# A change to a kernel

A Trainium2 kernel in raw Bass. Each change is traced through the code before it is run; then its result is given, and at the end why.

## The inputs

From the reference program:

~~~python
kernel_name = 'mk_adaln_d2_jaxref_r8_d1f6f8'
~~~

The reference program's inputs, by name, type and shape:

~~~text
L0_attn_x: float32 [16, 512, 128]
L0_attn_in_proj_w: float32 [128, 512]
L0_attn_conv_w: float32 [4, 1, 256]
L0_attn_conv_b: float32 [256]
L0_attn_x_proj_w: float32 [256, 48]
L0_attn_dt_proj_w: float32 [16, 256]
L0_attn_dt_proj_b: float32 [256]
L0_attn_A_log: float32 [256, 16]
L0_attn_D: float32 [256]
L0_attn_out_proj_w: float32 [256, 128]
L0_ffn_gate_w: float32 [8, 128]
L0_ffn_w1: float32 [8, 128, 512]
L0_ffn_b1: float32 [8, 512]
L0_ffn_w2: float32 [8, 512, 128]
L0_ffn_b2: float32 [8, 128]
L0_c: float32 [16, 128]
L0_wmod: float32 [128, 768]
L1_attn_Wq: float32 [128, 16, 64]
L1_attn_Wk: float32 [128, 16, 64]
L1_attn_Wv: float32 [128, 16, 64]
L1_attn_Wo: float32 [16, 64, 128]
L1_attn_proj: float32 [64, 64]
L1_attn_W1: float32 [128, 512]
L1_attn_b1: float32 [512]
L1_attn_W2: float32 [512, 128]
L1_attn_b2: float32 [128]
L1_attn_ln1_g: float32 [128]
L1_attn_ln1_b: float32 [128]
L1_attn_ln2_g: float32 [128]
L1_attn_ln2_b: float32 [128]
L1_ffn_gate_w: float32 [16, 128]
L1_ffn_w1: float32 [16, 64, 128]
L1_ffn_w2: float32 [16, 128, 64]
L1_ffn_sfc1: float32 [256, 128]
L1_ffn_sfc2: float32 [256, 128]
L1_ffn_sfc3: float32 [128, 256]
L1_c: float32 [16, 128]
L1_wmod: float32 [128, 768]
~~~

## The kernel

This version passes the check below. Parts that the changes do not touch are left out, as marked.

~~~python
from contextlib import ExitStack
import concourse.bass as bass
from concourse import mybir
F32 = mybir.dt.float32
F32R = mybir.dt.float32r
BF16 = mybir.dt.bfloat16
U32 = mybir.dt.uint32
ALU = mybir.AluOpType
ACT = mybir.ActivationFunctionType
AX = mybir.AxisListType
RMAX = bass.bass_isa.ReduceOp.max
P = 128
NB, T, D = 16, 512, 128
# ... lines 14 to 16 left out
NS = 16
# ... lines 18 to 21 left out
FC = FF // P
# ... lines 23 to 29 left out
EPS_MOD = 1e-5
EPS_ENC = 1e-6
# ... lines 32 to 41 left out
KEEP, KEEP_N = columns([("ident", P), ("iota", E1), ("wv", HD)])
ONCE, ONCE_N = columns([("wmod0", 6 * D), ("wmod1", 6 * D), ("c0", NB), ("c1", NB),
                        ("wkT", HD), ("wqT", HD), ("proj", P)])
ONE, ONE_N = columns([("inw", 2 * DI), ("convw", G * TAPS), ("convb", G), ("xw", G * P), ("dtw", DI),
                      ("dtb", G), ("alog", G * NS), ("dskip", G), ("outw", G * D), ("gate", E0),
                      ("b1", E0 * FC), ("w2", E0 * FF), ("b2", J * D), ("wk", HD)])
TWO, TWO_N = columns([("wq", HD), ("mw1", E1 * HE), ("s1", SC * P), ("s2", SC * P), ("w1", FF),
                      ("wo", HD), ("b1", FC), ("w2", FF), ("b2", T),
# ... lines 50 to 57 left out
class Chain:
    def __init__(self, eng, signal):
        self.eng, self.step_of, self.n, self.batch = eng, signal, 0, None
    def begin(self, batch):
        assert self.n in (0, self.step_of.per), (self.n, self.step_of.per)
        self.n, self.batch = 0, batch
# ... lines 64 to 67 left out
class Norm:
    def __init__(self, sb, sig, name, eps, xh=None):
# ... lines 70 to 75 left out
        self.sums, self.stats, self.veps, self.rstd, self.xhat, self.turned, self.out = (
            sig(name + "_" + n, 1) for n in ("sums", "stats", "veps", "rstd", "xhat", "turned", "out"))
def hold(eng, passed):
    eng.sem_inc(passed, 1)
def norm_dve(dve, ln, src, it, passed):
    norm_stats(dve, ln, src, it, passed)
    norm_apply(dve, ln, src, it)
def norm_stats(dve, ln, src, it, passed):
    dve.wait_ge(*ln.xhat(it, 0))
    for j in range(J):
        last = dve.bn_stats(ln.st[:, j, :], src[:, j, :])
    last.then_inc(ln.sums.sem, 1)
    dve.wait_ge(*ln.sums(it, 1))
    hold(dve, passed)
    for j in range(J):
        last = dve.bn_aggr(ln.mv[:, j, :], ln.st[:, j, :])
    last.then_inc(ln.stats.sem, 1)
def norm_apply(dve, ln, src, it):
    dve.wait_ge(*ln.rstd(it, 1))
    for j in range(J):
        last = dve.tensor_scalar(ln.xh[:, j, :], src[:, j, :], ln.mv[:, j, 0:1], ln.rs[:, j:j + 1],
                                 ALU.subtract, ALU.mult)
    last.then_inc(ln.xhat.sem, 1)
def norm_pool(pool, ln, half, it, passed):
    pool.wait_ge(*ln.stats(it, 1))
    hold(pool, passed)
# ... lines 102 to 104 left out
def norm_pe(pe, ln, ps, ident, it):
    pe.wait_ge(*ln.xhat(it, 1))
    for j in range(J):
        last = pe.transpose(ps[:, j * P:(j + 1) * P], ln.xh[:, j, :], ident)
    last.then_inc(ln.turned.sem, 1)
# ... lines 110 to 117 left out
def adaln_depth2(nc, x, keep, once, one, up1, two, pick16, pickd, out):
    ctx = ExitStack()
    with ctx:
# ... lines 121 to 143 left out
        ident, iota, wv = (keep_sb[:, KEEP[n][0]:KEEP[n][0] + KEEP[n][1]] for n in ("ident", "iota", "wv"))
# ... lines 145 to 154 left out
        with ExitStack() as part:
# ... lines 156 to 165 left out
            w_in, c_ready, fold, mods, gates, chain_s, gr_ready, gr_out, done_s, setup_dve = (
                sem(n) for n in ("setup_in", "c_ready", "folded", "mods", "gates", "gate_chain", "gate_rows_ready",
                                 "gate_rows_out", "folds_kept", "setup_dve"))
            with nc.Block() as block:
# ... lines 170 to 193 left out
                def _(pe):
# ... lines 195 to 213 left out
                    last.then_inc(gates, 1)
                @block.vector
                def _(dve):
# ... lines 217 to 222 left out
                    dve.wait_ge(gates, 1)
# ... lines 224 to 234 left out
        with ExitStack() as part:
# ... lines 236 to 248 left out
            w2 = V1("w2").rearrange("p (e f d) -> p e f d", e=E0, f=FC)
# ... lines 250 to 291 left out
            hid = sb("hid", [P, 2, FC, T])
            b2s = sb("b2s", [P, J, D])
            facc = sb("facc", [P, J, D])
            x2 = sb("x2", [P, J, D])
# ... lines 296 to 307 left out
            w_in, a_exp, a_neg, init, passed, w_high, w_low = (
# ... lines 309 to 322 left out
            (logits, lshift, lexp, gw, gturn, gT_ok, b2ps, b2_ok, up, hid_ok, down, taken, fsum, fgate, x2_ok,
             chainB) = (sig(n, p) for n, p in (
                 ("logits", 1), ("lshift", 1), ("lexp", 1), ("gw", 1), ("gturn", 1), ("gT_ok", 1), ("b2ps", 1),
                 ("b2_ok", 1), ("up", E0 * FC), ("hid_ok", E0 * FC), ("down", E0), ("taken", E0), ("fsum", 1),
# ... lines 327 to 333 left out
            SLOTS = NS + 1
# ... lines 335 to 342 left out
            TAKES = {slot + 1: e for slot, e in DOWNS.items() if slot + 1 < SLOTS}
# ... lines 344 to 348 left out
            ring += [f"up{n}" for n in range(8, 24)] + ["gates", "up24", "up25", "b2"]
            ring += [f"up{n}" for n in range(26, 32)] + ["ks0", "ks1", "g0", "g1"]
            freed = {"oproj": (BEF, ao_ok, 1), "turn3": (YES, L3.out, 1), "back3": (YES, h3n_ok, 1),
                     "turn2": (BEF, L2.out, 1), "gates": (BEF, gT_ok, 1), "b2": (BEF, b2_ok, 1)}
            freed.update({f"k{m}": (YES, ssum, m + 1) for m in range(2 * J)})
            freed.update({f"up{n}": (BEF, hid_ok, n + 1) for n in range(E0 * FC)})
# ... lines 355 to 360 left out
            freed.update({"logits": (BEF, lshift, 1), "turn1": (NXT, L1.out, 1), "xdbl": (NXT, s_rem, 1)})
# ... lines 362 to 366 left out
            uses[7] = ["logits", "z0", "z1", "turn1", "x0", "x1", "xdbl", "dt0", "dt1"]
# ... lines 368 to 393 left out
            with nc.Block() as block:
                @block.sync
                def _(sp):
# ... lines 397 to 399 left out
                    def step(s):
# ... lines 401 to 404 left out
                        if y is not None:
                            sp.wait_ge(*x2_ok(y, 1))
                            sp.dma_start(x2_dram[y], x2[:, :, :].rearrange("p j d -> p (j d)"))\
# ... lines 408 to 423 left out
                def _(act):
# ... lines 425 to 431 left out
                    def modulate1(n):
                        act.wait_ge(*L1.turned(n, 1))
# ... lines 434 to 492 left out
                    def modulate2(b):
                        act.wait_ge(*L2.turned(b, 1))
# ... lines 495 to 503 left out
                    def keep_gates(b):
                        act.wait_ge(*gturn(b, 1))
                        act.wait_ge(*b2ps(b, 0))
                        act.activation(gT[:, :], bank1("gates")[:, 0:P], ACT.Copy).then_inc(gT_ok.sem, 1)
# ... lines 508 to 512 left out
                    def relu(n, b):
                        e, f = divmod(n, FC)
# ... lines 515 to 518 left out
                    def modulate3(y):
                        act.wait_ge(*L3.turned(y, 1))
# ... lines 521 to 562 left out
                    def step(s):
                        y, b, a, n = roles(s)
                        for slot in range(SLOTS):
# ... lines 566 to 580 left out
                            if b is not None:
                                for q in UPS_PRE.get(slot, ()):
# ... lines 583 to 588 left out
                            if y is not None:
                                for m in KEYS_POST.get(slot, ())[:1]:
# ... lines 591 to 593 left out
                            if b is not None:
                                if slot == 3:
                                    modulate2(b)
                                for q in UPS_POST.get(slot, ()):
                                    relu(q, b)
                            if y is not None:
                                for m in KEYS_POST.get(slot, ())[1:]:
# ... lines 601 to 628 left out
                def _(pool):
# ... lines 630 to 642 left out
                    def largest_key(y):
                        pool.wait_ge(*call(y, 1))
                        pool.wait_ge(*mxr(y, 0))
                        hold(pool, passed)
                        pool.tensor_scalar(mxrun[:, :], mxrun[:, :], cb[:, 0:1], None, ALU.max).then_inc(mxr.sem, 1)
                        pool.wait_ge(*kv_out(y, 0))
                        hold(pool, passed)
                        pool.tensor_copy(Gs[:, HD + PR:], cb[:, :]).then_inc(kvc.sem, 1)
                    def step(s):
                        y, b, a, n = roles(s)
                        for slot in range(SLOTS):
# ... lines 654 to 657 left out
                            if b is not None and slot == 3:
                                norm_pool(pool, L2, half, b, passed)
                            if n is not None and slot == 6:
                                norm_pool(pool, L1, half, n, passed)
# ... lines 662 to 665 left out
                        if b is not None:
                            norm_pool(pool, L3, half, b, passed)
                    sweep(pool, step)
                @block.tensor
                def _(pe):
                    pe.wait_ge(w_in, 48)
                    pe.wait_ge(w_low, E0)
                    def turn1(n, s):
                        free1(pe, "turn1", s)
                        norm_pe(pe, L1, banks[bank_of["turn1"]], ident, n)
# ... lines 676 to 715 left out
                    def turn2(b, s):
                        free1(pe, "turn2", s)
                        norm_pe(pe, L2, banks[bank_of["turn2"]], ident, b)
                    def gate_logits(b, s):
                        free1(pe, "logits", s)
                        pe.wait_ge(*L2.out(b, 1))
                        for j in range(J):
                            last = pe.matmul(bank1("logits")[:, j * E0:(j + 1) * E0], hT2[:, j * P:(j + 1) * P],
                                             gatew, start=True, stop=True)
                        last.then_inc(logits.sem, 1)
                    def turn_gates(b, s):
                        pe.wait_ge(*gw(b, 1))
                        free1(pe, "gates", s)
                        pe.transpose(bank1("gates")[:, 0:P], gp[:, :, :].rearrange("p j e -> p (j e)"),
                                     ident).then_inc(gturn.sem, 1)
# ... lines 731 to 734 left out
                    def ups(n, b, s):
                        if n == 0:
                            pe.wait_ge(*h2_low(b, 1))
                        e, f = divmod(n, FC)
# ... lines 739 to 743 left out
                    def downs(e, b, s):
                        pe.wait_ge(*hid_ok(b, FC * (e + 1)))
                        free1(pe, f"down{e}", s)
                        for j in range(J):
                            for f in range(FC):
                                last = pe.matmul(bank1(f"down{e}")[:, j * D:(j + 1) * D],
                                                 hid[:, e % 2, f, j * P:(j + 1) * P], w2[:, e, f, :],
                                                 start=(f == 0), stop=(f == FC - 1))
                        last.then_inc(down.sem, 1)
                    def turn3(y, s):
                        free1(pe, "turn3", s)
                        norm_pe(pe, L3, banks[bank_of["turn3"]], ident, y)
                    def back3(y, s):
                        free1(pe, "back3", s)
                        pe.wait_ge(*L3.out(y, 1))
                        for j in range(J):
                            last = pe.transpose(bank1("back3")[:, j * D:(j + 1) * D], hT3[:, j * P:(j + 1) * P], ident)
# ... lines 761 to 769 left out
                    def largest(y, s):
                        pe.wait_ge(*bmx_ok(y, 1))
                        free1(pe, "largest", s)
                        pe.matmul(bank1("largest")[:, 0:P], bmx[:, 0:1].to_broadcast([P, P]), ident,
# ... lines 774 to 797 left out
                    def step(s):
                        y, b, a, n = roles(s)
                        for slot in range(SLOTS):
# ... lines 801 to 805 left out
                            if b is not None:
# ... lines 807 to 810 left out
                                for q in UPS_PRE.get(slot, ()):
# ... lines 812 to 825 left out
                            if y is not None:
                                for m in KEYS_POST.get(slot, ())[:1]:
# ... lines 828 to 830 left out
                            if b is not None:
                                if slot == 3:
                                    turn2(b, s)
                                for q in UPS_POST.get(slot, ()):
                                    ups(q, b, s)
                            if y is not None:
                                for m in KEYS_POST.get(slot, ())[1:]:
# ... lines 838 to 860 left out
                def _(dve):
# ... lines 862 to 931 left out
                    def first_residual(b, a):
# ... lines 933 to 935 left out
                        if a is not None:
                            dve.wait_ge(*L1.turned(a, 1))
# ... lines 938 to 943 left out
                        norm_stats(dve, L2, x1, b, passed)
                    def choose(b):
                        dve.wait_ge(*logits(b, 1))
                        dve.wait_ge(*taken(b, 0))
                        lg = bank1("logits")[:, 0:J * E0].rearrange("p (j e) -> p j e", j=J)
                        hold(dve, passed)
                        for j in range(J):
                            last = dve.max(m8[:, j, :], lg[:, j, :])
                        cB.step(last)
                        hold(dve, passed)
                        for j in range(J):
                            last = dve.max_index(idx[:, j, :], m8[:, j, :], lg[:, j, :])
                        cB.step(last)
                        dve.wait_ge(*gw(b, 0))
                        cB.step(dve.tensor_tensor(oh[:, :, :], mid(iota[:, 0:E0], J),
                                                  idx[:, :, 0:1].to_broadcast([P, J, E0]), ALU.is_equal))
                        dve.wait_ge(*lexp(b, 0))
                        dve.tensor_tensor(lm[:, :, :], lg, m8[:, :, 0:1].to_broadcast([P, J, E0]),
                                          ALU.subtract).then_inc(lshift.sem, 1)
                    def gates(b):
                        dve.wait_ge(*lexp(b, 1))
                        dve.wait_ge(*fsum(b, 0))
                        cB.step(dve.tensor_reduce(esum[:, :], ex[:, :, :], AX.X, ALU.add))
                        cB.step(dve.reciprocal(erec[:, :], esum[:, :]))
                        dve.wait_ge(*gturn(b, 0))
                        dve.tensor_tensor(gp[:, :, 0:E0], oh[:, :, :], inner(erec[:, :], E0),
                                          ALU.mult).then_inc(gw.sem, 1)
                    def take(e, b):
# ... lines 972 to 974 left out
                        hold(dve, passed)
# ... lines 976 to 978 left out
                    def second_residual(b):
# ... lines 980 to 992 left out
                        dve.tensor_tensor(x2[:, :, :], x1[:, :, :], facc[:, :, :], ALU.add).then_inc(x2_ok.sem, 1)
                        dve.wait_ge(*x2_ok(b, 1))
                        norm_stats(dve, L3, x2, b, passed)
# ... lines 996 to 1017 left out
                    def step(s):
                        y, b, a, n = roles(s)
                        cA.begin(n)
                        cB.begin(b)
                        cK.begin(y)
                        for slot in range(SLOTS):
# ... lines 1024 to 1026 left out
                            if y is not None:
                                if slot == 2:
                                    dve.wait_ge(*L3.turned(y, 0))
                                    norm_apply(dve, L3, x2, y)
                                for m in TILES.get(slot, ()):
                                    key_tile(m, y)
                            if b is not None:
                                if slot == 2:
                                    gated(b)
                                if slot == 3:
                                    norm_apply(dve, L2, x1, b)
# ... lines 1038 to 1044 left out
                            if n is not None:
                                if slot == 6:
                                    dve.wait_ge(*x_in(n, 16))
                                    norm_stats(dve, L1, xs, n, passed)
                                if slot == 7:
                                    if b is not None:
                                        dve.wait_ge(*L2.turned(b, 1))
                                    norm_apply(dve, L1, xs, n)
# ... lines 1053 to 1063 left out
                            if b is not None:
# ... lines 1065 to 1068 left out
                                if slot == 4:
                                    choose(b)
                                if slot == 12:
                                    gates(b)
# ... lines 1073 to 1082 left out
        sweep_two(nc, ctx, sem, sig, sbuf, banks, pair, ident, iota, wv, pq_dram, modc, ones, half, mxrun, nmx, two, pickd,
                  gate_rows, x2_dram, h3_dram, kv_dram, out_v)
def sweep_two(nc, ctx, sem, sig, sbuf, banks, pair, ident, iota, wv, pq_dram, modc, ones, half, mxrun, nmx, two, pickd,
              gate_rows, x2_dram, h3_dram, kv_dram, out_v):
    with ExitStack() as part:
# ... lines 1088 to 1094 left out
        w2 = V2("w2").rearrange("p (f d) -> p f d", f=FC)
# ... lines 1096 to 1127 left out
        x2 = sb("x2s", [P, J, D])
        gab = sb("gab", [P, D])
        gab2 = sb("gab2", [P, D])
        nb1 = sb("nb1", [P, FC])
# ... lines 1132 to 1135 left out
        hE = sb("hE", [P, FC, T])
        t6 = sb("t6", [P, J, D])
        x3 = sb("x3", [P, J, D])
        hT4 = sb("hT4", [P, T])
        h4h = sb("h4h", [P, T], F32R)
        h4l = sb("h4l", [P, T], F32R)
# ... lines 1142 to 1151 left out
        dT = sb("dT", [3 * 32, T], BF16)
# ... lines 1153 to 1160 left out
        w_in, init, nmx_ok, passed, w_high, w_low = (
# ... lines 1162 to 1164 left out
        L5, L6, L7 = (Norm(sb, sig, n, e) for n, e in (("n5", EPS_ENC), ("n6", EPS_ENC), ("n7", EPS_MOD)))
# ... lines 1166 to 1171 left out
        hsum_ok, h3_high, h3_low, o1_high, o1_low, h4_high, h4_low, d_mid, d_rem, d_remb, d_low = (
            sig(n, 1) for n in ("hsum_ok", "h3_high", "h3_low", "o1_high", "o1_low", "h4_high", "h4_low", "d_mid", "d_rem",
                                "d_remb", "d_low"))
        (w1ps, vb_ok, ee_ok, he, w2ps, gg_ok, t6a, t6b, x3_ok, x3_kept, lg_ok, gidx, gd_ok, gex_ok, disp_ok, dtp, dT_ok,
         xps, yps, th_ok, sl_ok, hm_ok, mo, fin, ob_ok, chainD) = (sig(n, p) for n, p in (
             ("w1ps", FC), ("vb_ok", FC), ("ee_ok", FC), ("he", FC), ("w2ps", 1), ("gg_ok", 1), ("t6a", 1),
             ("t6b", 1), ("x3_ok", 1), ("x3_kept", 1), ("lg_ok", 1), ("gidx", 1), ("gd_ok", 1), ("gex_ok", 1), ("disp_ok", 1),
             ("dtp", 1), ("dT_ok", 1), ("xps", NX), ("yps", NX), ("th_ok", NX), ("sl_ok", NX), ("hm_ok", NX),
             ("mo", 1), ("fin", 1), ("ob_ok", 1), ("chainD", 8)))
# ... lines 1181 to 1193 stand in the diff
            if at_slot(slot, 1) is not None:
                orderC += [(f"t{slot - 1}", ATT, qT_ok, slot)]
            if at_slot(slot, 3) is not None:
# ... lines 1197 to 1211 stand in the diff
            return s + off if 0 <= s + off < NB else None
        def make_ring(order, first, size):
            place = {name: n for n, (name, _, _, _) in enumerate(order)}
            def bank(name):
                return banks[first + place[name] % size]
            def free(pe, name, s):
                at = place[name]
# ... lines 1219 to 1227 left out
        bankC, freeC = make_ring(orderC, 0, 2)
        bankD, freeD = make_ring(orderD, 5, 2)
        def roles(s):
            return tuple(batch_at(s, off) for off in (ATT, FEED, MOE, KEYS))
# ... lines 1232 to 1238 left out
        with nc.Block() as block:
            @block.sync
            def _(sp):
# ... lines 1242 to 1249 left out
                def load_feed(d):
# ... lines 1251 to 1253 left out
                    sp.wait_ge(*L7.xhat(d, 0))
                    sp.dma_start(x2[:, :, :].rearrange("p j d -> p (j d)"), x2_dram[d]).then_inc(x2_in.sem, 16)
# ... lines 1256 to 1279 left out
            def _(act):
# ... lines 1281 to 1315 left out
                def first_norm(d):
                    act.wait_ge(*L5.turned(d, 1))
                    act.wait_ge(*w2ps(d, 0))
                    act.activation(o1T[:, :], bankD("turn5")[:, :], ACT.Identity, scale=g1, bias=be1)\
                       .then_inc(L5.out.sem, 1)
                    act.wait_ge(*L5.out(d, 1))
                    act.activation(o1h[:, :], o1T[:, :], ACT.Copy).then_inc(o1_high.sem, 1)
                def elu(f, d):
                    act.wait_ge(*w1ps(d, f + 1))
                    act.wait_ge(*he(d, f - 1 if f >= 2 else 0))
                    act.activation(vb[:, f % 2, :], bankD(f"w{f}")[:, :], ACT.Identity, bias=b1c[:, f:f + 1])
                    act.activation(ee[:, f % 2, :], bankD(f"w{f}")[:, :], ACT.Relu, scale=-1.0,
                                   bias=nb1[:, f:f + 1]).then_inc(vb_ok.sem, 1)
                    act.wait_ge(*vb_ok(d, f + 1))
                    act.activation(ee[:, f % 2, :], ee[:, f % 2, :], ACT.Exp, scale=-1.0).then_inc(ee_ok.sem, 1)
# ... lines 1331 to 1336 stand in the diff
                    act.wait_ge(*L7.out(d, 1))
                    act.wait_ge(*h4_low(d, 0))
                    act.wait_ge(*xps(d, 0))
                    act.wait_ge(*yps(d, 0))
                    act.activation(h4h[:, :], hT4[:, :], ACT.Copy).then_inc(h4_high.sem, 1)
                def gates(e):
                    act.wait_ge(*gd_ok(e, 1))
                    act.activation(gex[:, :], gd[:, :], ACT.Exp).then_inc(gex_ok.sem, 1)
                def keep_dispatch(e):
                    act.wait_ge(*dtp(e, 1))
                    act.wait_ge(*yps(e, 0))
                    act.wait_ge(*d_low(e, 0))
                    act.activation(dT[:, :], bankD("dT")[0:96, :], ACT.Copy)
                    act.activation(dR[:, :], bankD("dT")[0:96, :], ACT.Copy).then_inc(dT_ok.sem, 1)
                def round_dispatch(d):
                    act.wait_ge(*d_rem(d, 1))
                    act.activation(dRb[64:96, :], dR[64:96, :], ACT.Copy).then_inc(d_remb.sem, 1)
                def tanh(q, d):
                    act.wait_ge(*xps(d, q + 1))
                    act.wait_ge(*sl_ok(d, q - 1 if q >= 2 else 0))
                    act.activation(th[:, q % 2, :], bankD(f"x{q}")[:, :], ACT.Tanh, scale=0.5)\
                       .then_inc(th_ok.sem, 1)
                def step(s):
                    c, d, e, n = roles(s)
                    for slot in range(SLOTS):
                        if n is not None and slot == HALVES:
# ... lines 1363 to 1390 stand in the diff
            @block.gpsimd
            def _(pool):
                pool.memset(kvb[:, :, :], 0.0).then_inc(init, 1)
                pool.memset(disp[:, :, :, :], 0.0).then_inc(init, 1)
                pool.tensor_scalar(nmx[:, :], mxrun[:, :], -1.0, None, ALU.mult).then_inc(nmx_ok, 1)
                pool.wait_ge(w_in, 48)
                pool.tensor_scalar(nb1[:, :], b1c, -1.0, None, ALU.mult).then_inc(nmx_ok, 1)
                def step(s):
                    c, d, e, n = roles(s)
                    if d is not None:
                        pool.wait_ge(*gab_in(d, 16))
                        pool.wait_ge(*x3_ok(d, 0))
# ... lines 1403 to 1406 left out
                        pool.tensor_tensor(x2[:, :, :], x2[:, :, :], mid(gbe[:, :], J), ALU.add).then_inc(t6b.sem, 1)
                        norm_pool(pool, L6, half, d, passed)
# ... lines 1409 to 1412 left out
                        pool.tensor_tensor(x2[:, :, :], x2[:, :, :], t6[:, :, :], ALU.add).then_inc(x3_ok.sem, 1)
                        norm_pool(pool, L7, half, d, passed)
                    if c is not None:
                        norm_pool(pool, L5, half, c, passed)
# ... lines 1417 to 1421 left out
                    if d is not None:
                        pool.wait_ge(*x3_ok(d, 1))
                        pool.wait_ge(*ob_ok(d, 0))
                        hold(pool, passed)
                        pool.tensor_copy(x3[:, :, :], x2[:, :, :]).then_inc(x3_kept.sem, 1)
                sweep(pool, step)
            @block.tensor
            def _(pe):
# ... lines 1430 to 1452 left out
                def residual(c):
                    pe.wait_ge(*L5.xhat(c, 0))
                    for j in range(J):
                        pe.matmul(banks[4][:, j * D:(j + 1) * D], h3[:, j * P:(j + 1) * P], ident,
                                  start=(j == 0), stop=False, skip_group_check=True)
                def turn_features(m, c, s_at):
                    freeC(pe, f"t{m}", s_at)
                    pe.wait_ge(*qe(c, m + 1))
                    for k in range(4):
                        last = pe.transpose(bankC(f"t{m}")[:, k * P:(k + 1) * P],
                                            uq[:, m % 2, k * P:(k + 1) * P], ident)
# ... lines 1464 to 1474 left out
                def turn_quotient(m, c, s_at):
                    freeC(pe, f"a{m}", s_at)
                    pe.wait_ge(*at_ok(c, m + 1))
                    for k in range(4):
                        last = pe.transpose(bankC(f"a{m}")[:, k * P:(k + 1) * P],
                                            at[:, m % 2, k * P:(k + 1) * P], ident)
# ... lines 1481 to 1489 left out
                def feed_first(f, d, s_at):
                    if f == 0:
                        pe.wait_ge(*o1_low(d, 1))
                    freeD(pe, f"w{f}", s_at)
                    split_product(pe, bankD(f"w{f}"), halves("w1", f * P, P), (o1h[:, :], o1l[:, :]))\
                        .then_inc(w1ps.sem, 1)
                def feed_second(f, d, moe):
                    if f == 0:
                        if moe is not None:
                            pe.wait_ge(*fin(moe, 0))
                        pe.matmul(banks[7][:, :], ones[0:1, :], b2r[0:1, :], start=True, stop=False,
                                  skip_group_check=True)
                        for j in range(J):
                            pe.matmul(banks[7][:, j * D:(j + 1) * D], o1T[:, j * P:(j + 1) * P], ident,
                                      start=False, stop=False, skip_group_check=True)
                    pe.wait_ge(*he(d, f + 1))
                    for j in range(J):
                        last = pe.matmul(banks[7][:, j * D:(j + 1) * D], hE[:, f, j * P:(j + 1) * P],
                                         w2[:, f, :], start=False, stop=(f == FC - 1), skip_group_check=True)
                    if f == FC - 1:
                        last.then_inc(w2ps.sem, 1)
                def logits(d, s_at):
                    freeD(pe, "lg", s_at)
                    pe.wait_ge(*L7.out(d, 1))
                    for j in range(J):
                        last = pe.matmul(bankD("lg")[:, j * E1:(j + 1) * E1], hT4[:, j * P:(j + 1) * P], gatew,
                                         start=True, stop=True)
                    last.then_inc(lg_ok.sem, 1)
                def turn_dispatch(d, s_at):
                    freeD(pe, "dT", s_at)
                    pe.wait_ge(*disp_ok(d, 1))
                    for j in range(J):
                        last = pe.transpose(bankD("dT")[0:96, j * P:(j + 1) * P],
                                            disp[:, j, :, :].rearrange("p k e -> p (k e)"), ident)
                    last.then_inc(dtp.sem, 1)
                def hidden(q, d, s_at):
                    w = halves("s1", q * P, P) if q < SC else halves("mw1", (q - SC) * P, P)
                    if q == 0:
                        pe.wait_ge(*h4_low(d, 1))
                    freeD(pe, f"x{q}", s_at)
                    split_product(pe, bankD(f"x{q}"), w, (h4h[:, :], h4l[:, :])).then_inc(xps.sem, 1)
                def factor(q, d, s_at):
                    freeD(pe, f"y{q}", s_at)
                    if q < SC:
                        last = split_product(pe, bankD(f"y{q}"), halves("s2", q * P, P), (h4h[:, :], h4l[:, :]))
                    else:
                        pe.wait_ge(*d_mid(d, 1))
                        pe.wait_ge(*d_low(d, 1))
                        last = pe.matmul(bankD(f"y{q}"), pick[:, q - SC, :], dT[:, :], start=True, stop=True)
                    last.then_inc(yps.sem, 1)
# ... lines 1540 to 1546 left out
                    for j in range(J):
                        last = pe.matmul(banks[7][:, j * D:(j + 1) * D], hm[:, q, j * P:(j + 1) * P], w,
                                         start=(q == 0 and j == 0), stop=(q == NX - 1), skip_group_check=True)
                    if q == NX - 1:
                        last.then_inc(mo.sem, 1)
                def step(s):
                    c, d, e, n = roles(s)
# ... lines 1554 to 1574 stand in the diff
                            turn_features(at_slot(slot, 1), c, s)
                        if e is not None and slot in XQ:
                            factor(XQ[slot], e, s)
                        if c is not None and at_slot(slot, 2) is not None:
# ... lines 1579 to 1591 stand in the diff
                        if n is not None:
                            if slot == HALVES + 1:
                                key_values(n, s)
                sweep(pe, step)
            @block.vector
            def _(dve):
                dve.wait_ge(w_in, 48)
# ... lines 1599 to 1607 left out
                cC, cD, cH = Chain(dve, chainC), Chain(dve, chainD), Chain(dve, chainH)
                attn = banks[4][:, :].rearrange("p (j d) -> p j d", j=J)
                ffn = banks[7][:, :].rearrange("p (j d) -> p j d", j=J)
                def low_half(low_part, x, high_half, high_ok, low_ok, it):
                    dve.wait_ge(*high_ok(it, 1))
                    dve.tensor_tensor(low_part[:, :], x[:, :], high_half[:, :].bitcast(F32), ALU.subtract)\
                       .then_inc(low_ok.sem, 1)
# ... lines 1615 to 1631 left out
                def keys(c):
# ... lines 1633 to 1639 left out
                    for s in range(2):
# ... lines 1641 to 1643 left out
                        for k in range(2):
                            r = slice(k * DH, (k + 1) * DH)
                            hold(dve, passed)
# ... lines 1647 to 1655 left out
                    dve.wait_ge(*att(c, m - 1 if m >= 2 else 0))
                    dve.tensor_tensor(at[:, m % 2, :].rearrange("p (b h k) -> p b h k", b=2, h=4),
                                      heads[:, :, :, 0:DH], rds.unsqueeze(3).to_broadcast([P, 2, 4, DH]),
                                      ALU.mult).then_inc(at_ok.sem, 1)
                def elu(f, d):
                    if f == 0:
                        dve.wait_ge(*w2ps(d, 0))
# ... lines 1663 to 1669 stand in the diff
                    for j in range(J):
                        last = dve.max(m8[:, j, :], lg[:, j, :])
                    cD.step(last)
                    hold(dve, passed)
                    for j in range(J):
                        last = dve.max_index(idx[:, j, :], m8[:, j, :], lg[:, j, :])
                    last.then_inc(gidx.sem, 1)
# ... lines 1677 to 1682 stand in the diff
                    dve.wait_ge(*gex_ok(d, 1))
                    cD.step(dve.tensor_scalar(gsum[:, :], gex[:, :], 1.0, None, ALU.add))
                    cD.step(dve.reciprocal(gw1[:, :], gsum[:, :]))
                    cD.step(dve.tensor_tensor(gw2[:, :], gex[:, :], gw1[:, :], ALU.mult))
                    cD.step(dve.tensor_tensor(oh1[:, :, :], oh1[:, :, :], inner(gw1[:, :], E1), ALU.mult))
                    cD.step(dve.tensor_tensor(oh2[:, :, :], oh2[:, :, :], inner(gw2[:, :], E1), ALU.mult))
                    dve.wait_ge(*dtp(d, 0))
                    dve.tensor_tensor(disp[:, :, :, 0:E1], oh1[:, :, :].unsqueeze(2).to_broadcast([P, J, 3, E1]),
                                      oh2[:, :, :].unsqueeze(2).to_broadcast([P, J, 3, E1]), ALU.add)\
                       .then_inc(disp_ok.sem, 1)
                def split_dispatch(d):
                    dve.wait_ge(*dT_ok(d, 1))
                    dve.tensor_tensor(dT[32:64, :], dR[32:64, :], dT[32:64, :], ALU.subtract).then_inc(d_mid.sem, 1)
                    dve.tensor_tensor(dR[64:96, :], dR[64:96, :], dT[64:96, :], ALU.subtract).then_inc(d_rem.sem, 1)
                def low_dispatch(d):
                    dve.wait_ge(*d_remb(d, 1))
                    dve.tensor_tensor(dT[64:96, :], dR[64:96, :], dRb[64:96, :], ALU.subtract).then_inc(d_low.sem, 1)
                def silu(q, d):
                    dve.wait_ge(*th_ok(d, q + 1))
                    dve.wait_ge(*hm_ok(d, q - 1 if q >= 2 else 0))
                    dve.scalar_tensor_tensor(sl[:, q % 2, :], th[:, q % 2, :], 1.0, bankD(f"x{q}")[:, :],
                                             ALU.add, ALU.mult).then_inc(sl_ok.sem, 1)
                    dve.wait_ge(*sl_ok(d, q + 1))
                    dve.wait_ge(*yps(d, q + 1))
                    if q == 0:
                        dve.wait_ge(*mo(d, 0))
                    dve.scalar_tensor_tensor(hm[:, q, :], sl[:, q % 2, :], 0.5, bankD(f"y{q}")[:, :],
                                             ALU.mult, ALU.mult).then_inc(hm_ok.sem, 1)
# ... lines 1711 to 1763 stand in the diff
                        dve.wait_ge(*ob_ok(e, 0))
                        dve.wait_ge(*gab2_in(e, 16))
                        dve.tensor_tensor(fo[:, :, :], ffn, mid(gab2[:, :], J), ALU.mult).then_inc(fin.sem, 1)
                sweep(dve, step)
def kernel(**inputs):
    import ml_dtypes
    import numpy as np
# ... lines 1771 to 1788 left out
    ident = np.eye(P, dtype=np.float32)
    iota = np.tile(np.arange(E1, dtype=np.float32), (P, 1))
    keep = pack(KEEP, KEEP_N, {"ident": ident, "iota": iota, "wv": A["L1_attn_Wv"]})
# ... lines 1792 to 1803 left out
    one = pack(ONE, ONE_N, {
# ... lines 1805 to 1809 left out
        "b1": A["L0_ffn_b1"].reshape(E0 * FC, P).T,
        "w2": A["L0_ffn_w2"].reshape(E0, FC, P, D).transpose(2, 0, 1, 3), "b2": b2, "wk": A["L1_attn_Wk"]})
# ... lines 1812 to 1816 left out
    two = pack(TWO, TWO_N, {
        "wq": A["L1_attn_Wq"], "wo": chunks(A["L1_attn_Wo"].reshape(HD, D), PR), "w1": A["L1_attn_W1"],
        "b1": A["L1_attn_b1"].reshape(FC, P).T, "w2": chunks(A["L1_attn_W2"], FC),
# ... lines 1820 to 1837 left out
~~~

## The check

Each version is built for the chip and then run in the instruction-level simulator with its race detector on. The run must end, and the outputs must be finite and agree with the reference within bounds. A version can fail by a data race, a semaphore race, a deadlock, NaN or inf, wrong values, a read of memory that it has not written, or a refusal by the build. The simulator fills memory that was never written with NaN and refuses most reads of bytes that still belong to an earlier tile.

## Change 1, to the kernel above

~~~diff
--- before.py
+++ after.py
@@ -1181,13 +1181,13 @@
         SLOTS = M + 4
         ATT, FEED, MOE, KEYS = 0, -1, -2, 1
         XQ = {q + 1: q for q in range(NX)}
-        DOWN = {7: (0, 1), 8: (2, 3), 9: (4, 5), 10: (6, 7), 11: (8, 9)}
-        WF = {f + 1: f for f in range(FC)}
-        WD = {f + 2: f for f in range(FC)}
-        HALVES, NORM7 = 9, 10
+        DOWN = {6: (0,), 7: (1, 2), 8: (3, 4), 9: (5,), 10: (6,), 11: (7, 8, 9)}
+        WF = {1: (0,), 2: (1, 2), 3: (3,)}
+        WD = {2: (0,), 3: (1, 2), 4: (3,)}
+        NORM5, NORM7, HALVES, LOGITS, GATES = 1, 8, 9, 9, 10
         def at_slot(slot, lag):
             return slot - lag if 0 <= slot - lag < M else None
-        orderC, orderD = [], [("turn5", FEED, L5.out, 1), ("lg", MOE, gidx, 1)]
+        orderC, orderD = [], []
         for slot in range(SLOTS):
             if slot < M:
                 orderC += [(f"q{slot}", ATT, qsq, slot + 1), (f"d{slot}", ATT, qu, slot + 1)]
@@ -1197,15 +1197,18 @@
                 orderC += [(f"a{slot - 3}", ATT, aT_ok, slot - 2)]
             if slot == HALVES + 1:
                 orderC += [("kv0", KEYS, kvb_ok, 1), ("kv1", KEYS, kvb_ok, 1)]
-            if slot == NORM7:
-                orderD += [("turn7", FEED, L7.out, 1)]
+            if slot == NORM5:
+                orderD += [("turn5", FEED, L5.out, 1)]
+            if slot == SLOTS - 1:
+                orderD += [("dT", FEED, dT_ok, 1)]
             if slot in XQ:
                 q = XQ[slot]
                 orderD += [(f"x{q}", MOE, sl_ok, q + 1), (f"y{q}", MOE, hm_ok, q + 1)]
-            if slot == 1:
-                orderD += [("dT", MOE, dT_ok, 1)]
-            if slot in WF:
-                orderD += [(f"w{WF[slot]}", FEED, vb_ok, WF[slot] + 1)]
+            orderD += [(f"w{f}", FEED, vb_ok, f + 1) for f in WF.get(slot, ())]
+            if slot == NORM7:
+                orderD += [("turn7", FEED, L7.out, 1)]
+            if slot == LOGITS:
+                orderD += [("lg", FEED, gidx, 1)]
         def batch_at(s, off):
             if not isinstance(s, int):
                 return s + off if off >= 0 else s - (-off)
@@ -1331,6 +1334,8 @@
                 def modulate(d):
                     act.wait_ge(*L7.turned(d, 1))
                     act.wait_ge(*lg_ok(d, 0))
+                    act.wait_ge(*h4_high(d, 0))
+                    act.wait_ge(*h4_low(d, 0))
                     act.activation(hT4[:, :], bankD("turn7")[:, :], ACT.Identity, scale=modc[:, 1, d, 3:4],
                                    bias=modc[:, 1, d, 2:3]).then_inc(L7.out.sem, 1)
                 def feed_half(d):
@@ -1363,28 +1368,28 @@
                             key_halves(n)
                         if c is not None and slot < M:
                             square(slot, c)
-                        if d is not None and slot == 0:
+                        if e is not None and slot == 0:
+                            round_dispatch(e)
+                        if d is not None and slot == NORM5:
                             first_norm(d)
-                        if d is not None and slot == NORM7:
-                            modulate(d)
-                        if d is not None and slot == NORM7 + 1:
+                        if d is not None and slot == SLOTS - 1:
                             feed_half(d)
+                            keep_dispatch(d)
                         if e is not None and slot in XQ:
                             tanh(XQ[slot], e)
                         if c is not None and slot < M:
                             feature(slot, c)
                         if c is not None and at_slot(slot, 1) is not None:
                             keep_features(at_slot(slot, 1), c)
-                        if e is not None and slot == 0:
-                            gates(e)
-                        if e is not None and slot == 2:
-                            round_dispatch(e)
-                        if e is not None and slot == 1:
-                            keep_dispatch(e)
+                        if d is not None and slot == GATES:
+                            gates(d)
                         if c is not None and at_slot(slot, 3) is not None:
                             keep_quotient(at_slot(slot, 3), c)
-                        if d is not None and slot in WF:
-                            elu(WF[slot], d)
+                        if d is not None:
+                            for f in WF.get(slot, ()):
+                                elu(f, d)
+                            if slot == NORM7:
+                                modulate(d)
                         if n is not None and slot == HALVES:
                             keys(n)
                 sweep(act, step)
@@ -1554,21 +1559,17 @@
                     for slot in range(SLOTS):
                         if c is not None and slot < M:
                             query(slot, c, "q", s)
-                        if slot == 0:
-                            if d is not None:
-                                freeD(pe, "turn5", s)
-                                norm_pe(pe, L5, bankD("turn5"), ident, d)
-                            if e is not None:
-                                logits(e, s)
+                        if d is not None and slot == NORM5:
+                            freeD(pe, "turn5", s)
+                            norm_pe(pe, L5, bankD("turn5"), ident, d)
                         if c is not None and at_slot(slot, 4) is not None:
                             output(at_slot(slot, 4), c)
+                        if d is not None and slot == SLOTS - 1:
+                            turn_dispatch(d, s)
                         if c is not None and slot < M:
                             query(slot, c, "d", s)
                         if c is not None and slot == 3:
                             residual(c)
-                        if d is not None and slot == NORM7:
-                            freeD(pe, "turn7", s)
-                            norm_pe(pe, L7, bankD("turn7"), ident, d)
                         if e is not None and slot in XQ:
                             hidden(XQ[slot], e, s)
                         if c is not None and at_slot(slot, 1) is not None:
@@ -1579,13 +1580,16 @@
                             numerators(at_slot(slot, 2), c)
                         if c is not None and at_slot(slot, 3) is not None:
                             turn_quotient(at_slot(slot, 3), c, s)
-                        if e is not None and slot == 1:
-                            turn_dispatch(e, s)
                         if d is not None:
-                            if slot in WF:
-                                feed_first(WF[slot], d, s)
-                            if slot in WD:
-                                feed_second(WD[slot], d, e)
+                            for f in WF.get(slot, ()):
+                                feed_first(f, d, s)
+                            for f in WD.get(slot, ()):
+                                feed_second(f, d, e)
+                            if slot == NORM7:
+                                freeD(pe, "turn7", s)
+                                norm_pe(pe, L7, bankD("turn7"), ident, d)
+                            if slot == LOGITS:
+                                logits(d, s)
                         if e is not None:
                             for q in DOWN.get(slot, ()):
                                 down(q, e, d)
@@ -1663,7 +1667,7 @@
                     dve.wait_ge(*ee_ok(d, f + 1))
                     dve.scalar_tensor_tensor(hE[:, f, :], ee[:, f % 2, :], -1.0, vb[:, f % 2, :],
                                              ALU.add, ALU.max).then_inc(he.sem, 1)
-                def gates(d):
+                def choose(d):
                     lg = bankD("lg")[:, 0:J * E1].rearrange("p (j e) -> p j e", j=J)
                     dve.wait_ge(*lg_ok(d, 1))
                     hold(dve, passed)
@@ -1677,6 +1681,7 @@
                     dve.wait_ge(*gidx(d, 1))
                     dve.wait_ge(*gex_ok(d, 0))
                     dve.tensor_tensor(gd[:, :], m8[:, :, 1], m8[:, :, 0], ALU.subtract).then_inc(gd_ok.sem, 1)
+                def gates(d):
                     for k, oh in enumerate((oh1, oh2)):
                         cD.step(dve.tensor_tensor(oh[:, :, :], mid(iota[:, 0:E1], J),
                                                   idx[:, :, k:k + 1].to_broadcast([P, J, E1]), ALU.is_equal))
@@ -1711,53 +1716,55 @@
                 def step(s):
                     c, d, e, n = roles(s)
                     cC.begin(c)
-                    cD.begin(e)
+                    cD.begin(d)
                     cH.begin(n)
                     for slot in range(SLOTS):
-                        if e is not None and slot == 3:
-                            low_dispatch(e)
                         if n is not None and slot == HALVES:
                             dve.wait_ge(*qd(n, 0))
                             low_half(h3l, h3, h3h, h3_high, h3_low, n)
                             sum_keys(n)
                         if c is not None and slot < M:
                             exponent(slot, c)
-                        if d is not None and slot == 0:
+                        if d is not None and slot == NORM5:
                             dve.wait_ge(*w1ps(d, 0))
                             low_half(o1l, o1T, o1h, o1_high, o1_low, d)
-                        if e is not None and slot == 0:
-                            gates(e)
+                        if e is not None and slot == 1:
+                            low_dispatch(e)
+                        if d is not None and slot == GATES:
+                            choose(d)
                         if e is not None and slot in XQ:
                             silu(XQ[slot], e)
-                        if e is not None and slot == 2:
-                            split_dispatch(e)
                         if d is not None:
-                            if slot == 6:
+                            if slot == 5:
                                 dve.wait_ge(*w2ps(d, 1))
                                 dve.wait_ge(*t6a(d, 0))
                                 norm_stats(dve, L6, ffn, d, passed)
-                            if slot == 7:
+                            if slot == 6:
                                 norm_apply(dve, L6, ffn, d)
-                            if slot == NORM7 + 1:
-                                dve.wait_ge(*yps(d, 0))
-                                low_half(h4l, hT4, h4h, h4_high, h4_low, d)
-                            if slot in WD:
-                                elu(WD[slot], d)
+                            if slot == NORM7:
+                                norm_apply(dve, L7, x2, d)
+                            if slot == GATES:
+                                gates(d)
+                            for f in WD.get(slot, ()):
+                                elu(f, d)
                         if c is not None and at_slot(slot, 2) is not None:
                             quotient(at_slot(slot, 2), c)
-                        if d is not None:
-                            if slot == 8:
-                                dve.wait_ge(*x3_ok(d, 1))
-                                dve.wait_ge(*L7.turned(d, 0))
-                                norm_stats(dve, L7, x2, d, passed)
-                            if slot == 9:
-                                norm_apply(dve, L7, x2, d)
+                        if d is not None and slot == NORM7 - 1:
+                            dve.wait_ge(*x3_ok(d, 1))
+                            dve.wait_ge(*L7.turned(d, 0))
+                            norm_stats(dve, L7, x2, d, passed)
                     if n is not None:
                         keys(n)
+                    if d is not None:
+                        dve.wait_ge(*yps(d, 0))
+                        low_half(h4l, hT4, h4h, h4_high, h4_low, d)
                     if c is not None:
                         dve.wait_ge(*wo_ok(c, M))
                         dve.wait_ge(*L5.turned(c, 0))
                         norm_stats(dve, L5, attn, c, passed)
+                    if d is not None:
+                        split_dispatch(d)
+                    if c is not None:
                         norm_apply(dve, L5, attn, c)
                     if e is not None:
                         dve.wait_ge(*mo(e, 1))
~~~

### Trace

1. The diff, hunk by hunk.
   - Tables: DOWN, WF, WD, NORM5, NORM7, LOGITS and GATES are new. Ring D (banks 5 and 6) is reordered, and "lg" and "dT" move from MOE to FEED.
   - ACT `modulate`: waits on h4_high and h4_low added before the hT4 write.
   - ACT step: first_norm to slot 1, round_dispatch(e) to slot 0, feed_half and keep_dispatch(d) to the last slot, gates(d) to slot 10, modulate to slot 8, elu by table.
   - PE step: turn5 to slot 1, turn_dispatch(d) to the last slot, turn7 to slot 8, logits(d) to slot 9.
   - DVE: `gates` split into `choose` and `gates`; cD follows d; L6 at slots 5 and 6, L7 at 7 and 8; low_half and split_dispatch move to the tail.

2. Sizes. `XQ = {q + 1: q ...}` and DOWN reaching q=9 give NX=10. The final DOWN slot of 11 fits `SLOTS = M + 4` with M=8, so SLOTS=12. WF and WD cover f=0..3 once each, and DOWN covers 0..9 once.

3. Ring D places: turn5 0, x0 1, y0 2, w0 3, x1 4, y1 5, w1 6, w2 7, x2 8, y2 9, w3 10, x3 11, y3 12, then pairs up to x7 19, y7 20, turn7 21, x8 22, y8 23, lg 24, x9 25, y9 26, dT 27. The total is 28 and even, so parity holds across steps. PE issues slot 1 as turn5, x0, y0, w0; slot 8 as x7, y7, turn7; slot 9 as x8, y8, lg; slot 11 as dT. That matches the list. The body of `free` for absent roles is left out.

4. Does the early ring deadlock? At slot 2, w1 needs x1 freed (sl_ok 2) and w2 needs y1 freed (hm_ok 2). Both come from DVE silu(1), which precedes elu(0) there. ACT elu(2) needs he 1, from DVE elu(0) at slot 2, whose ee_ok 1 came from ACT slot 1. At slot 3, y2 needs w2 freed (vb_ok 3), already issued by ACT at slot 2. ACT elu(3) needs he 2, from DVE elu(1) at slot 3 after silu(2), and tanh(2) precedes elu(3) on ACT. PE feed_second(1) and (2) follow feed_first(3), and DVE elu(2) needs only ee_ok 3. No cycle.

5. Slots 7 to 9. DVE slot 7 waits x3_ok, which Pool produces after L6.xhat from DVE slot 6. L7 stats follow, Pool computes rstd, and DVE slot 8 applies. PE turn7 needs x7 freed (sl_ok 8), from silu(7), which precedes norm_apply on DVE. ACT modulate runs last in slot 8, after tanh(7). y8 needs L7.out. lg needs x8 freed (sl_ok 9), and silu(8) needs y8, which PE issues before logits. This closes.

6. Slot 10. x9 needs y8 freed (hm_ok 9), from DVE slot 9. y9 needs lg freed, that is gidx 1. DVE issues `choose` before `silu(9)`, so y9 is not held behind the silu that waits for it. ACT runs tanh(9), then gates(d), which needs gd_ok from choose. DVE gates then gets gex_ok. ACT keep_quotient(7) follows, and it feeds PE output(7) in slot 11 and the freeing of a7 for kv1. None of those is needed by choose.

7. Slot 11 and tail. PE runs output(7), then turn_dispatch: dT needs x9 freed (sl_ok 10), and disp_ok came at DVE slot 10. ACT feed_half waits xps(d,0) and yps(d,0), batch e's products, already issued by PE slot 10. keep_dispatch waits dtp, yps(d,0) and d_low(d,0). DVE runs keys(n), low_half (h4_high), L5 stats, split_dispatch (dT_ok), norm_apply L5. Pool's L5 work needs only the stats. No circle in the printed lines.

8. Is hT4 overwritten while read? Its readers are logits, the feed_half copy and low_half. modulate now waits `lg_ok(d, 0)`, `h4_high(d, 0)` and `h4_low(d, 0)`, covering all three. h4h and h4l are overwritten only after yps(d,0); the Trainium skill's TensorE page states matmuls complete in program order, so the xps matmuls before it are complete as well. hidden(0) in the next step waits `h4_low(e, 1)`.

9. Dispatch buffers across the step boundary. keep_dispatch(d) writes dT and dR after batch e's yps and d_low. split_dispatch(d) waits dT_ok and signals d_mid and d_rem. The next step's round_dispatch waits d_rem; its dRb write follows the previous low_dispatch because keep_dispatch on ACT already waited d_low. low_dispatch at slot 1 waits d_remb. Factors with q ≥ SC wait d_mid and d_low under e. Every pair is ordered.

10. Gating scratch. The chainD count is 1 in choose (the max) and 7 in gates (oh1, oh2, gsum, gw1, gw2, and two multiplies), 8 in all, matching `("chainD", 8)`. `cD.begin(d)` follows the role. gates reads idx after the DVE waited gidx. The next choose overwrites m8 and idx after split_dispatch waited dT_ok, which follows disp_ok. oh1 and oh2 are safe by the same chain, and disp is guarded by `dtp(d, 0)`.

11. Bank 7. feed_second(3) lands at slot 4, and DVE reads ffn at slots 5 and 6. down(0) moves to slot 6, the slot of norm_apply L6. Could PE overwrite ffn mid-read? The guard of `down` for q=0 lies in left-out lines. The call passes d, and the old tables had the same relation (apply at 7, down at 7), so a slot position alone never ordered it. If that guard is L6.xhat, the apply sits in slot 6 after exponent(6) and silu(5), and nothing before it needs down(0), so no hang. The printed lines show no fault. Later downs use q below slot, with hm_ok already due. The next feed_second(0) waits fin.

12. Bank reads by two engines. x banks are read by tanh, then by silu after th_ok. lg is read by DVE alone. dT in bank 6 is read by ACT alone, and next-step x0, also bank 6, waits dT_ok. turn5 in bank 5 waits y9's hm_ok. The skill's PSUM page makes bank and quadrant the unit of collision; these waits separate them.

13. o1 path. first_norm at slot 1 waits w2ps(d,0), which covers old o1T and o1h readers. DVE low_half waits w1ps(d,0) and o1_high, and feed_first(0) waits o1_low. ACT first_norm precedes tanh(0) and PE turn5 precedes x0, so low_half is not blocked.

14. Weighing. The riskiest new access is modulate's hT4 write at slot 8, closed by `act.wait_ge(*h4_low(d, 0))` and its partner on h4_high. The tightest order is lg against y9, closed by choose preceding silu(9). What stays unshown is `free` and the guard in `down`. The forecast is a pass.

Verdict before the run: it passes the check (chance of passing: 84 in 100).

### Result

The version passed the check.

## Why change 1 passed

A near version deadlocked:

~~~text
DeadlockException: Deadlock detected!
simulate(): machine quiescent with 7 timeline(s) still parked — deadlock:
  Core 0: DVE waits for PE, PE waits for DVE.
  The program has branches, so an instruction said to be still to come may never run.
  Core 0: DVE is stuck at I-12025 (TensorScalarPtr, kernel.py:1713): yps (Sem182) is 9 and must be >= 10. PE I-9925 (Matmult, kernel.py:1543) would add 1, but comes 1 instruction after I-9924, where PE is stuck; 40 more instructions would add to it.
[cut]
~~~

From that version to this one:

~~~diff
--- before.py
+++ after.py
@@ -1668,5 +1668,5 @@
                     dve.scalar_tensor_tensor(hE[:, f, :], ee[:, f % 2, :], -1.0, vb[:, f % 2, :],
                                              ALU.add, ALU.max).then_inc(he.sem, 1)
-                def gates(d):
+                def choose(d):
                     lg = bankD("lg")[:, 0:J * E1].rearrange("p (j e) -> p j e", j=J)
                     dve.wait_ge(*lg_ok(d, 1))
@@ -1682,4 +1682,5 @@
                     dve.wait_ge(*gex_ok(d, 0))
                     dve.tensor_tensor(gd[:, :], m8[:, :, 1], m8[:, :, 0], ALU.subtract).then_inc(gd_ok.sem, 1)
+                def gates(d):
                     for k, oh in enumerate((oh1, oh2)):
                         cD.step(dve.tensor_tensor(oh[:, :, :], mid(iota[:, 0:E1], J),
@@ -1730,4 +1731,6 @@
                         if e is not None and slot == 1:
                             low_dispatch(e)
+                        if d is not None and slot == GATES:
+                            choose(d)
                         if e is not None and slot in XQ:
                             silu(XQ[slot], e)
~~~

The order most easily broken is in ring D around slot 10. `lg` is place 24 and `y9` place 26, so both use `banks[5]`, and `("lg", FEED, gidx, 1)` makes `y9` wait for `gidx`. On the vector queue, `silu(9)` waits `dve.wait_ge(*yps(d, q + 1))`, a count of 10.

In the near version the two maxima that end in `last.then_inc(gidx.sem, 1)` were still inside `gates(d)`, which is issued after `silu(XQ[slot], e)` in slot 10. The vector engine waited for `y9`, and `y9` waited for `gidx`, which stood behind that wait. The message fits this: DVE and PE wait for each other, and `yps` is 9 and must be >= 10, with PE stuck at I-9924, one instruction before I-9925. I-9924 is likely the wait inside `freeD(pe, "y9", s)`; the message does not name its semaphore.

The passing version splits off `choose` and calls it under `slot == GATES` before `silu`. `choose` needs `lg_ok`, from `logits(d, s)` in slot 9, and its `lg` bank waits only for `sl_ok` 9, which `silu(8)` has already given.

The rule comes from the code, and the message and the repair agree with it: on one in-order queue, the instruction that frees a bank must precede the wait for that bank's next user.

On a chip. No chip run of this version is shown, and a pass in the simulator leaves that open.

The trace in hindsight. The forecast was right. Step 6 decided it: "DVE issues `choose` before `silu(9)`, so y9 is not held behind the silu that waits for it", and the near run shows exactly that hang. The places recount: `lg` 24, `x9` 25, `y9` 26, `dT` 27. 

At least three steps rest partly on left-out lines. Step 2 takes M=8, which is not printed. Step 5 has Pool's `x3_ok` follow L6.xhat, where the deciding lines are cut. Step 11 leaves the guard of `down` for q=0 open. The body of `free` is cut too. The pass settles these doubts for the simulator only.

To carry over. When a tile is added to a shared bank ring, find the next tile in its bank and check that each engine issues the freeing increment ahead of any wait that needs that next tile.
